# Destination rows for empty expert slots in the scatter back to token order: a larger DRAM staging tensor, a table of spare rows, and the index computation on VectorE

A Trainium2 kernel in raw Bass, reviewed for correctness before it was run.

## The reference

~~~python
import numpy as np
import jax
import jax.numpy as jnp
def _softmax(x, axis=-1):
    return jax.nn.softmax(x, axis=axis)
def _gelu(x):
    return jax.nn.gelu(x, approximate=True)
def _silu(x):
    return jax.nn.silu(x)
def _sigmoid(x):
    return jax.nn.sigmoid(x)
def _layernorm(x, axis=-1, eps=1e-05):
    m = jnp.mean(x, axis=axis, keepdims=True)
    v = jnp.var(x, axis=axis, keepdims=True)
    return (x - m) / jnp.sqrt(v + eps)
def _scatter_add(tgt, idx, src, axis=0):
    return tgt.at[idx].add(src)
def _segment_sum(src, seg, n):
    return jax.ops.segment_sum(src, seg, n)
kernel_name = 'mk_seq_preln_d1_jaxref_r8_cb44a8'
def setup_inputs(seed: int=0):
    np.random.seed(seed)
    _w = jnp.asarray
    def _L0_attn_setup():
        import jax, jax.numpy as jnp
        import numpy as np
        FEATS = 128
        HEAD = 16
        HEAD_DIM = FEATS // HEAD
        EPS = 1e-12
        def _l2norm(t):
            n = jnp.sqrt(jnp.sum(t * t, axis=-1, keepdims=True))
            return t / jnp.maximum(n, EPS)
        key = jax.random.key(seed)
        ks = jax.random.split(key, 10)
        s = 0.02
        inp = {'x': jax.random.normal(ks[0], (4, 256, FEATS), dtype=jnp.float32), 'Wq': jax.random.normal(ks[1], (FEATS, FEATS), dtype=jnp.float32) * s, 'bq': jnp.zeros((FEATS,), dtype=jnp.float32), 'Wk': jax.random.normal(ks[2], (FEATS, FEATS), dtype=jnp.float32) * s, 'bk': jnp.zeros((FEATS,), dtype=jnp.float32), 'Wv': jax.random.normal(ks[3], (FEATS, FEATS), dtype=jnp.float32) * s, 'bv': jnp.zeros((FEATS,), dtype=jnp.float32), 'Wo': jax.random.normal(ks[4], (FEATS, FEATS), dtype=jnp.float32) * s, 'bo': jnp.zeros((FEATS,), dtype=jnp.float32), 'm': jnp.full((HEAD,), 0.5, dtype=jnp.float32)}
        return inp
    _L0_attn_in = _L0_attn_setup()
    def _L0_ffn_setup():
        import jax, jax.numpy as jnp
        import numpy as np
        B, S, H = (2, 256, 128)
        N, F, SF, K = (16, 128, 512, 1)
        key = jax.random.key(seed)
        ks = jax.random.split(key, 7)
        std = 0.02
        return {'hidden_states': jax.random.normal(ks[0], (B, S, H), dtype=jnp.float32), 'router_w': jax.random.normal(ks[1], (N, H), dtype=jnp.float32) * std, 'gate_up_proj': jax.random.normal(ks[2], (N, H, 2 * F), dtype=jnp.float32) * std, 'down_proj': jax.random.normal(ks[3], (N, F, H), dtype=jnp.float32) * std, 'shared_gate_w': jax.random.normal(ks[4], (SF, H), dtype=jnp.float32) * std, 'shared_up_w': jax.random.normal(ks[5], (SF, H), dtype=jnp.float32) * std, 'shared_down_w': jax.random.normal(ks[6], (H, SF), dtype=jnp.float32) * std}
    _L0_ffn_in = _L0_ffn_setup()
    _d = {'L0_attn_x': _L0_attn_in['x'], 'L0_attn_Wq': _L0_attn_in['Wq'], 'L0_attn_bq': _L0_attn_in['bq'], 'L0_attn_Wk': _L0_attn_in['Wk'], 'L0_attn_bk': _L0_attn_in['bk'], 'L0_attn_Wv': _L0_attn_in['Wv'], 'L0_attn_bv': _L0_attn_in['bv'], 'L0_attn_Wo': _L0_attn_in['Wo'], 'L0_attn_bo': _L0_attn_in['bo'], 'L0_attn_m': _L0_attn_in['m'], 'L0_ffn_router_w': _L0_ffn_in['router_w'], 'L0_ffn_gate_up_proj': _L0_ffn_in['gate_up_proj'], 'L0_ffn_down_proj': _L0_ffn_in['down_proj'], 'L0_ffn_shared_gate_w': _L0_ffn_in['shared_gate_w'], 'L0_ffn_shared_up_w': _L0_ffn_in['shared_up_w'], 'L0_ffn_shared_down_w': _L0_ffn_in['shared_down_w']}
    _x0 = _d['L0_attn_x']
    _d['L0_attn_x'] = jax.random.normal(jax.random.fold_in(jax.random.key(seed), 1), (4, 1024, 128), dtype=_x0.dtype)
    del _x0
    return _d
def reference(L0_attn_x, L0_attn_Wq, L0_attn_bq, L0_attn_Wk, L0_attn_bk, L0_attn_Wv, L0_attn_bv, L0_attn_Wo, L0_attn_bo, L0_attn_m, L0_ffn_router_w, L0_ffn_gate_up_proj, L0_ffn_down_proj, L0_ffn_shared_gate_w, L0_ffn_shared_up_w, L0_ffn_shared_down_w):
    def _L0_attn_ref(x, Wq, bq, Wk, bk, Wv, bv, Wo, bo, m):
        import jax, jax.numpy as jnp
        import numpy as np
        FEATS = 128
        HEAD = 16
        HEAD_DIM = FEATS // HEAD
        EPS = 1e-12
        def _l2norm(t):
            n = jnp.sqrt(jnp.sum(t * t, axis=-1, keepdims=True))
            return t / jnp.maximum(n, EPS)
        b, n, f = x.shape
        def proj(W, bias):
            y = x @ W + bias
            return y.reshape(b, n, HEAD, HEAD_DIM).transpose(0, 2, 1, 3)
        q = _l2norm(proj(Wq, bq))
        k = _l2norm(proj(Wk, bk))
        v = proj(Wv, bv)
        sim = jnp.einsum('bhid,bhjd->bhij', q, k)
        sigma_m = jax.nn.sigmoid(m).reshape(1, HEAD, 1, 1)
        scaling = jnp.asarray(n, dtype=x.dtype) ** sigma_m
        attn = sim / scaling
        out = jnp.einsum('bhij,bhjd->bhid', attn, v)
        out = out.transpose(0, 2, 1, 3).reshape(b, n, f)
        return out @ Wo + bo
    def _L0_ffn_ref(hidden_states, router_w, gate_up_proj, down_proj, shared_gate_w, shared_up_w, shared_down_w):
        import jax, jax.numpy as jnp
        import numpy as np
        B, S, H = (2, 256, 128)
        N, F, SF, K = (16, 128, 512, 1)
        b, s, h = hidden_states.shape
        hidden = hidden_states.reshape(-1, h)
        t = hidden.shape[0]
        logits = hidden @ router_w.T
        top_vals, top_idx = jax.lax.top_k(logits, K)
        scores = jnp.full_like(logits, -jnp.inf)
        scores = scores.at[jnp.arange(t)[:, None], top_idx].set(top_vals)
        scores = jax.nn.sigmoid(scores.astype(jnp.float32)).astype(hidden.dtype)
        routed_in = hidden[None, :, :] * scores.T[:, :, None]
        gate_up = jnp.einsum('nth,nhf->ntf', routed_in, gate_up_proj)
        gate, up = jnp.split(gate_up, 2, axis=-1)
        routed_out = jnp.einsum('ntf,nfh->nth', up * jax.nn.silu(gate), down_proj)
        expert_sum = routed_out.sum(axis=0)
        shared = jax.nn.silu(hidden @ shared_gate_w.T) * (hidden @ shared_up_w.T) @ shared_down_w.T
        return (shared + expert_sum).reshape(b, s, h)
    x = L0_attn_x
    x = x + _L0_attn_ref(_layernorm(x, axis=-1), L0_attn_Wq, L0_attn_bq, L0_attn_Wk, L0_attn_bk, L0_attn_Wv, L0_attn_bv, L0_attn_Wo, L0_attn_bo, L0_attn_m)
    x = x + _L0_ffn_ref(_layernorm(x, axis=-1), L0_ffn_router_w, L0_ffn_gate_up_proj, L0_ffn_down_proj, L0_ffn_shared_gate_w, L0_ffn_shared_up_w, L0_ffn_shared_down_w)
    return x
_drawn_inputs = setup_inputs
def setup_inputs(seed=0):
    import zlib
    import numpy as np
    out = dict(_drawn_inputs(seed))
    spreads = {'L0_attn_bq': (0.0, 0.392),
     'L0_attn_bk': (0.0, 0.1),
     'L0_attn_bv': (0.0, 0.1),
     'L0_attn_bo': (0.0, 0.1),
     'L0_attn_m': (0.5, 0.6)}
    factors = {'L0_ffn_router_w': 8.0,
     'L0_ffn_gate_up_proj': 8.0,
     'L0_ffn_down_proj': 8.0,
     'L0_ffn_shared_gate_w': 4.85,
     'L0_ffn_shared_up_w': 4.812,
     'L0_ffn_shared_down_w': 4.825}
    for name, (base, spread) in spreads.items():
        noise = np.random.default_rng([zlib.crc32(name.encode()), seed]).standard_normal(out[name].shape)
        drawn = base * np.exp(spread * noise) if base else spread * noise
        out[name] = jnp.asarray(drawn.astype(out[name].dtype))
    for name, factor in factors.items():
        out[name] = (out[name] * factor).astype(out[name].dtype)
    return out
~~~

## The kernel before

This version failed with a data race:

~~~text
RaceCondition: Single-core race (core 0)
WRITE(y_rows) without proper synchronization with prior op WRITE(y_rows) that updates back to 32, but this WRITE only waited on back >= 0. Both are SDMA packets (numbered per (queue, engine) ring, over the whole run, in the order their producers registered them): prior is packets on SWDGE queue 0 (qPoolDynamic) engines 7,8,9,10,11,12,13,14,15 (#33 on engine 0); current is packets on SWDGE queue 0 (qPoolDynamic) engines 14,15 (#35 on engine 0): the two DMAs spray these bytes over their engines differently (or the simulator does not know which engine moves which byte of one of them, as for a DMA [cut]
Prior Instruction I-402 :  PL DMACopy out=[dt.float32@y_rows_set:[[128, 4097], [1, 128]]] in=[dt.float32@yg_set+128:[[6144, 128], [1, 128]], dt.int32@home_set+1:[[48, 128], [1, 1]], R[Pool_last_index_400]] queue=qPoolDynamic mode=Copy oob_is_err=True cce_op=AluOpType.bypass single_packet=False ant_dge_precooked=False  update:S[back]+=16
Current Instruction I-408 :  PL DMACopy out=[dt.float32@y_rows_set:[[128, 4097], [1, 128]]] in=[dt.float32@yg_set+384:[[6144, 128], [1, 128]], dt.int32@home_set+3:[[48, 128], [1, 1]], R[Pool_last_index_406]] queue=qPoolDynamic mode=Copy oob_is_err=True cce_op=AluOpType.bypass single_packet=False ant_dge_precooked=False  update:S[back]+=16
~~~

Parts that the change does not touch are left out, as marked.

~~~python
from contextlib import ExitStack
import numpy as np
import concourse.bass as bass
from concourse import mybir
ALU = mybir.AluOpType
ACT = mybir.ActivationFunctionType
AX = mybir.AxisListType
F32 = mybir.dt.float32
F32R = mybir.dt.float32r
I32 = mybir.dt.int32
P = 128
def build_block(nc, x, Wq, bq, Wk, bk, Wv, bv, Wo, bo, m, router_w, gate_up, down, shared_gate, shared_up,
                shared_down, out):
    B, S, D = x.shape
    HEADS = m.shape[0]
    HD = D // HEADS
    E, _, F2 = gate_up.shape
    F = F2 // 2
    SF = shared_gate.shape[0]
    T = B * S
    NT = T // P
    TB = S // P
    Q = 4
    NQ = NT // Q
    QB = TB // Q
    KC = SF // P
    NG = -(-(NT + E - 1) // Q)
    SLOT_TILES = NG * Q
    SLOTS = SLOT_TILES * P
    QKV = 3 * D
    W = D + 1
    QRING = 2
    RING = 3
    EPS = 1e-5
    EC = 4
    C1 = 4
    ZERO_LOADS = 8
    ZW = SLOT_TILES * W // ZERO_LOADS
    FINAL = (NQ - 2) // (NQ - C1 - 1)
    POOL_QUADS = 6
    assert D == P and F == P and QB == 2 and NG == 12 and KC == 4
    x_slots = nc.dram_tensor("x_slots", (SLOTS, W), F32, kind="Internal").ap()
    y_rows = nc.dram_tensor("y_rows", (1 + T, D), F32, kind="Internal").ap()
    x_rows = x.rearrange("b (j p) d -> p (b j) d", p=P)
    out_rows = out.rearrange("b (j p) d -> p (b j) d", p=P)
    with ExitStack() as ctx:
        def sb(name, shape, dt=F32):
            return ctx.enter_context(nc.sbuf_tensor(name, shape, dt))
        def sem(name):
            return ctx.enter_context(nc.semaphore(name))
        xres = sb("xres", [P, NT, D])
        h_rows = sb("h_rows", [P, NT, W])
        hT = sb("hT", [P, 2, T], F32R)
        st1 = sb("st1", [P, NT, 6])
        mv1 = sb("mv1", [P, NT, 2])
        rs1 = sb("rs1", [P, NT])
        nm2 = sb("nm2", [P, NT])
        st2 = sb("st2", [P, NT, 6])
        mv2 = sb("mv2", [P, NT, 2])
        rs2 = sb("rs2", [P, NT])
        w_o = sb("w_o", [P, D])
        ident = sb("ident", [P, P])
        before = sb("before", [P, P])
        ones = sb("ones", [P, P])
        eps_col = sb("eps_col", [P, 1])
        zero_col = sb("zero_col", [P, 1])
        rwT = sb("rwT", [P, 2, E], F32R)
        sgT = sb("sgT", [P, 2, SF], F32R)
        suT = sb("suT", [P, 2, SF], F32R)
        sdT = sb("sdT", [P, 2, KC * D], F32R)
        w_gu = sb("w_gu", [P, 2, E, F2], F32R)
        w_dn = sb("w_dn", [P, E, D])
        sg_act = sb("sg_act", [P, 2, 512])
        s_act = sb("s_act", [P, 2, 512])
        s_spl = sb("s_spl", [P, 2, 2, 512], F32R)
        yT = sb("yT", [P, 512])
        top = sb("top", [P, NT])
        score = sb("score", [P, NT])
        cnt = sb("cnt", [P, E])
        tot_i = sb("tot_i", [P, E], I32)
        til_i = sb("til_i", [P, E], I32)
        til = sb("til", [P, E])
        til_end = sb("til_end", [P, E])
        base = sb("base", [P, E])
        pos_f = sb("pos_f", [P, NT])
        pos = sb("pos", [P, NT], I32)
        eid_f = sb("eid_f", [1, SLOT_TILES])
        eid = sb("eid", [1, NG + 3, 2, Q], I32)
        rank_key = sb("rank_key", [P, NT, E])
        run_mask = sb("run_mask", [P, E, NT])
        tile_no = sb("tile_no", [1, SLOT_TILES, E])
        with ExitStack() as attention:
            def sb_a(name, shape, dt=F32):
                return attention.enter_context(nc.sbuf_tensor(name, shape, dt))
            w_raw = sb_a("w_raw", [P, 2, EC, F2])
            qkv = sb_a("qkv", [P, QRING, Q, QKV])
            sq = sb_a("sq", [P, Q, 2 * D])
            xT = sb_a("xT", [P, 2, Q * P])
            hT_raw = sb_a("hT_raw", [P, 2, Q * P])
            qT = sb_a("qT", [P, RING, Q * P])
            ss = sb_a("ss", [P, 2, Q, 2 * HEADS])
            rn = sb_a("rn", [P, 2, Q, 2 * HEADS])
            vkm = sb_a("vkm", [P, 2, D])
            wb = sb_a("wb", [P, 2, D])
            w_qkv = sb_a("w_qkv", [P, QKV])
            b_qkv = sb_a("b_qkv", [P, QKV])
            center = sb_a("center", [P, P])
            w_c = sb_a("w_c", [P, QKV])
            b_o = sb_a("b_o", [P, D])
            m_col = sb_a("m_col", [P, 1])
            m_tmp = sb_a("m_tmp", [P, 4])
            head_mask = sb_a("head_mask", [P, D])
            rw_in = sb_a("rw_in", [E, D])
            sg_in = sb_a("sg_in", [P, KC, D])
            su_in = sb_a("su_in", [P, KC, D])
            sd_in = sb_a("sd_in", [P, SF])
        xgT = sb("xgT", [P, 2, 2, Q * P], F32R)
        e_actT = sb("e_actT", [P, 2, Q * P])
        xg = sb("xg", [P, 2, Q, W])
        eg_act = sb("eg_act", [P, 2, Q, F])
        e_act = sb("e_act", [P, 2, Q, F])
        yg = sb("yg", [P, SLOT_TILES, D])
        home = sb("home", [P, SLOT_TILES], I32)
        key = sb("key", [P, NT, E])
        ktop = sb("ktop", [P, NT])
        hot = sb("hot", [P, E, NT])
        run = sb("run", [P, E, NT])
        past = sb("past", [1, SLOT_TILES, E])
        bank = [ctx.enter_context(nc.psum_tensor(f"bank{i}", [P, 512], F32)) for i in range(4)]
        pair = ctx.enter_context(nc.psum_tensor("quad_banks", [P, 4, 512], F32))
        ps_xT, ps_qy, ps_vk, ps_log = bank
        ps_yT, ps_y = bank[0], bank[1]
        ps_gT, ps_aT, ps_yg = bank[0], bank[1], bank[2]
        setup_bank = bank[3]
        ld_x = [sem(f"ld_x{c}") for c in range(NQ)]
        ld_we = [sem(f"ld_we{n}") for n in range(E // EC)]
        ld_wd, ld_m = sem("ld_wd"), sem("ld_m")
        ld_wa, ld_ws = sem("ld_wa"), sem("ld_ws")
        we_hi, we_lo = sem("we_hi"), sem("we_lo")
        k_ids = sem("k_ids")
        k_col, k_id, k_pool = sem("k_col"), sem("k_id"), sem("k_pool")
        z_done, zero_st = sem("z_done"), sem("zero_st")
        dch = sem("dch")
        ach = sem("ach")
        m_step = sem("m_step")
        var1, std1, rstd1 = sem("var1"), sem("std1"), sem("rstd1")
        center_rdy, wc_mm, wc_rdy, bo_add = sem("center_rdy"), sem("wc_mm"), sem("wc_rdy"), sem("bo_add")
        xT_mm, xT_sb = sem("xT_mm"), sem("xT_sb")
        qkv_mm, qkv_sb, sq_done, ss_done = sem("qkv_mm"), sem("qkv_sb"), sem("sq_done"), sem("ss_done")
        ssum, nrm, rn_rdy = sem("ssum"), sem("nrm"), sem("rn_rdy")
        v_rdy, q_rdy = sem("v_rdy"), sem("q_rdy")
        vk_mm, vkm_rdy, wb_mm, wb_rdy = sem("vk_mm"), sem("vkm_rdy"), sem("wb_mm"), sem("wb_rdy")
        qT_mm, qT_sb, y_mm, x1_rdy = sem("qT_mm"), sem("qT_sb"), sem("y_mm"), sem("x1_rdy")
        var2, std2, rstd2, h_rdy = sem("var2"), sem("std2"), sem("rstd2"), sem("h_rdy")
        su_mm, su_cp, su_lo, log_mm = sem("su_mm"), sem("su_cp"), sem("su_lo"), sem("log_mm")
        hT_hi_rdy, hT_rdy = sem("hT_hi_rdy"), sem("hT_rdy")
        top_rdy, score_rdy, hs_rdy, cnt_rdy, cnt_mm, pos_rdy, eid_rdy = (
            sem("top_rdy"), sem("score_rdy"), sem("hs_rdy"), sem("cnt_rdy"), sem("cnt_mm"), sem("pos_rdy"),
            sem("eid_rdy"))
        hs_pool, scat = sem("hs_pool"), sem("scat")
        s_gu_mm, s_silu, s_act_rdy, s_hi, s_spl_rdy, s_dn_mm = (
            sem("s_gu_mm"), sem("s_silu"), sem("s_act_rdy"), sem("s_hi"), sem("s_spl_rdy"), sem("s_dn_mm"))
        yT_sb, yT_mm, y_free = sem("yT_sb"), sem("yT_mm"), sem("y_free")
        xg_ld = [sem("xg_ld0"), sem("xg_ld1")]
        gT_mm, gT_sb, e_gu_mm, e_silu, e_act_rdy = (
            sem("gT_mm"), sem("gT_sb"), sem("e_gu_mm"), sem("e_silu"), sem("e_act_rdy"))
        gT_hi = sem("gT_hi")
        aT_mm, aT_sb, e_dn_mm, yg_rdy = sem("aT_mm"), sem("aT_sb"), sem("e_dn_mm"), sem("yg_rdy")
        home_rdy, back = sem("home_rdy"), sem("back")
        ld_y = sem("ld_y")
        fin, out_st = sem("fin"), sem("out_st")
        block = ctx.enter_context(nc.Block())
        def tiles(c):
            return range(Q * c, Q * c + Q)
        STEPS = NQ + 4
        SPLIT_STEPS = (1, 3, 5, 7)
        def live(c):
            return 0 <= c < NQ
        turns = [("x", 0)] + [(kind, c) for s in range(STEPS) for kind, c in (("h", s - 4), ("x", s + 1)) if live(c)]
        turn_no = {turn: n + 1 for n, turn in enumerate(turns)}
        def slots(dram, g):
            return dram[bass.ds(g * (Q * P), Q * P), :].rearrange("(j p) d -> p j d", p=P)
        def gate_up_banks(par):
            return pair[:, 2 * par:2 * par + 2, :].rearrange("p a (b n) -> p (a b) n", b=2)
        def over_groups(step, eng):
            step(0, 0, (0,))
            step(0, 1, (1, 0))
            step(1, 0, (2, 1, 0))
            step(1, 1, (3, 2, 1, 0))
            step(2, 0)
            step(2, 1)
            with eng.Fori(3, NG // 2) as i:
                step(i, 0)
                step(i, 1)
            step(NG // 2, 0, (3, 2, 1))
            step(NG // 2, 1, (3, 2))
            step(NG // 2 + 1, 0, (3,))
        @block.sync
        def _(sp):
            for c in range(NQ):
                sp.dma_start(xres[:, Q * c:Q * c + Q, :], x_rows[:, Q * c:Q * c + Q, :]).then_inc(ld_x[c], 16)
            sp.dma_start(sg_in[:], shared_gate.rearrange("(k f) h -> f k h", f=P)).then_inc(ld_ws, 16)
            sp.dma_start(su_in[:], shared_up.rearrange("(k f) h -> f k h", f=P)).then_inc(ld_ws, 16)
# ... lines 204 to 217 left out
            sp.dma_start(w_dn[:], down.rearrange("e f h -> f e h")).then_inc(ld_wd, 16)
            def load_group(g, par):
                sp.dma_start(xg[:, par], slots(x_slots, g)).then_inc(xg_ld[par], 16)
            def experts(i, par, stages=(3, 2, 1, 0)):
                g = i * 2 + par
                if 0 in stages:
                    if not (isinstance(i, int) and g < 2):
                        sp.wait_ge(gT_mm, g - 1)
                        sp.wait_ge(home_rdy, g - 1)
                    load_group(g, par)
            sp.wait_ge(scat, 16 * NT)
            over_groups(experts, sp)
            sp.wait_ge(back, 16 * SLOT_TILES)
            y_home = y_rows[1:1 + T, :].rearrange("(j p) d -> p j d", p=P)
            for c in range(NQ):
                sp.dma_start(h_rows[:, Q * c:Q * c + Q, 0:D], y_home[:, Q * c:Q * c + Q, :]).then_inc(ld_y, 16)
            for c in range(NQ):
                sp.wait_ge(fin, c + 1)
                sp.dma_start(out_rows[:, Q * c:Q * c + Q, :], xres[:, Q * c:Q * c + Q, :]).then_inc(out_st, 16)
            sp.wait_ge(out_st, 16 * NQ)
        @block.gpsimd
        def _(pool):
            g = nc.gpsimd
            g.memset(eps_col[:], EPS)
            g.memset(zero_col[:], 0.0).then_inc(k_col, 1)
            g.memset(ident[:], 0.0)
            g.memset(before[:], 1.0)
            g.memset(ones[:], 1.0)
            g.memset(head_mask[:], 1.0)
            g.memset(run_mask[:], 1.0)
            g.memset(w_raw[:, 1], 0.0).then_inc(z_done, 1)
            pool.wait_ge(z_done, 1)
            g.affine_select(out=ident[:], in_=ident[:], compare_op=ALU.not_equal, fill=1.0, base=0,
                            pattern=[[-1, P]], channel_multiplier=1).then_inc(k_id, 1)
            g.affine_select(out=before[:], in_=before[:], compare_op=ALU.is_gt, fill=0.0, base=0,
                            pattern=[[1, P]], channel_multiplier=-1)
            g.affine_select(out=head_mask[:], in_=head_mask[:], compare_op=ALU.is_ge, fill=0.0, base=0,
                            pattern=[[-HD, HEADS], [0, HD]], channel_multiplier=1).then_inc(k_pool, 1)
            g.affine_select(out=run_mask[:], in_=run_mask[:], compare_op=ALU.not_equal, fill=0.0, base=0,
                            pattern=[[0, E], [1, NT]], channel_multiplier=0)
            g.iota(h_rows[:, :, D], pattern=[[P, NT]], base=1, channel_multiplier=1,
                   allow_small_or_imprecise_dtypes=True).then_inc(k_ids, 1)
            g.iota(rank_key[:], pattern=[[0, NT], [-1, E]], base=E, channel_multiplier=0,
                   allow_small_or_imprecise_dtypes=True)
            g.iota(tile_no[:], pattern=[[1, SLOT_TILES], [0, E]], base=0, channel_multiplier=0,
                   allow_small_or_imprecise_dtypes=True)
            pool.wait_ge(k_pool, 1)
            g.affine_select(out=head_mask[:], in_=head_mask[:], compare_op=ALU.is_ge, fill=0.0, base=HD - 1,
                            pattern=[[HD, HEADS], [0, HD]], channel_multiplier=-1).then_inc(k_pool, 1)
            def scale_heads(c, col, r_col, done):
                pool.wait_ge(rn_rdy, c + 1)
                v = qkv[:, c % QRING, :, col:col + D].rearrange("p j (n d) -> p j n d", d=HD)
                r = rn[:, c % 2, :, r_col:r_col + HEADS].unsqueeze(3).broadcast_to([P, Q, HEADS, HD])
                g.tensor_tensor(v, v, r, ALU.mult).then_inc(done, 1)
            def add_bo(c):
                if c == 0:
                    pool.wait_ge(ld_wa, 16 * 8)
                pool.wait_ge(var1, c + 1)
                pool.wait_ge(xT_mm, turn_no["x", c])
                r = xres[:, Q * c:Q * c + Q, :]
                g.tensor_tensor(r, r, b_o[:].unsqueeze(1).broadcast_to([P, Q, D]), ALU.add).then_inc(bo_add, 1)
            def hT_lo(c):
                pool.wait_ge(hT_hi_rdy, c + 1)
                g.tensor_tensor(hT[:, 1, 512 * c:512 * c + 512], hT_raw[:, c % 2],
                                hT[:, 0, 512 * c:512 * c + 512].bitcast(F32), ALU.subtract).then_inc(hT_rdy, 1)
            def split_lo(n):
                e = slice(n * EC, n * EC + EC)
                pool.wait_ge(we_hi, n + 1)
                g.tensor_tensor(w_gu[:, 1, e, :], w_raw[:, n % 2], w_gu[:, 0, e, :].bitcast(F32), ALU.subtract
                                ).then_inc(we_lo, 1)
            for s in range(STEPS):
                if live(s - 1):
                    scale_heads(s - 1, 2 * D, HEADS, v_rdy)
                    scale_heads(s - 1, 0, 0, q_rdy)
                    add_bo(s - 1)
                if live(s - 4):
                    hT_lo(s - 4)
                if s in SPLIT_STEPS:
                    split_lo(SPLIT_STEPS.index(s))
            pool.wait_ge(score_rdy, 1)
            pool.wait_ge(xT_mm, 2 * NQ)
            for c in range(POOL_QUADS):
                t = slice(Q * c, Q * c + Q)
                g.tensor_tensor(h_rows[:, t, 0:D], h_rows[:, t, 0:D], score[:, t].unsqueeze(2).broadcast_to([P, Q, D]), ALU.mult
                                ).then_inc(hs_pool, 1)
            pool.wait_ge(zero_st, 16 * ZERO_LOADS)
            pool.wait_ge(pos_rdy, 1)
            pool.wait_ge(k_ids, 1)
            for t in range(NT):
                if t < Q * POOL_QUADS:
                    pool.wait_ge(hs_pool, t // Q + 1)
                else:
                    pool.wait_ge(hs_rdy, t - Q * POOL_QUADS + 1)
                g.indirect_dma_start(out=x_slots, out_offset=bass.IndirectOffsetOnAxis(ap=pos[:, t:t + 1], axis=0),
                                     in_=h_rows[:, t, :], in_offset=None).then_inc(scat, 16)
            for g_no in range(NG):
                pool.wait_ge(home_rdy, g_no + 1)
                pool.wait_ge(yg_rdy, g_no + 1)
                for n in range(Q * g_no, Q * g_no + Q):
                    g.indirect_dma_start(out=y_rows, out_offset=bass.IndirectOffsetOnAxis(ap=home[:, n:n + 1], axis=0),
                                         in_=yg[:, n, :], in_offset=None).then_inc(back, 16)
        @block.scalar
        def _(act):
            a = nc.scalar
            act.dma_start(m_col[:], m.unsqueeze(1).broadcast_to([HEADS, HD])).then_inc(ld_m, 16)
            for dst, src in ((w_qkv[:, 0:D], Wq), (w_qkv[:, D:2 * D], Wk), (w_qkv[:, 2 * D:QKV], Wv),
                             (b_qkv[:, 0:D], bq.partition_broadcast(P)), (b_qkv[:, D:2 * D], bk.partition_broadcast(P)),
                             (b_qkv[:, 2 * D:QKV], bv.partition_broadcast(P)),
                             (b_o[:], bo.partition_broadcast(P)), (w_o[:], Wo)):
                act.dma_start(dst, src).then_inc(ld_wa, 16)
            act.wait_ge(ld_m, 16)
            act.wait_ge(k_col, 1)
            a.activation(m_tmp[:, 0:1], m_col[:], ACT.Exp, bias=zero_col[:], scale=-1.0).then_inc(ach, 1)
            act.wait_ge(m_step, 1)
            a.activation(m_tmp[:, 3:4], m_tmp[:, 2:3], ACT.Exp, bias=zero_col[:],
                         scale=-float(np.log(S))).then_inc(ach, 1)
            def std(dst, mv, var, done, c):
                t = slice(Q * c, Q * c + Q)
                act.wait_ge(var, c + 1)
                a.activation(dst[:, t], mv[:, t, 1], ACT.Sqrt, bias=eps_col[:], scale=1.0).then_inc(done, 1)
            def norm_h(c):
                act.wait_ge(rstd2, c + 1)
# ... lines 340 to 435 left out
            def shared(lo, hi):
# ... lines 437 to 451 left out
                yT_copy(hi - 1)
            def experts(i, par, stages=(3, 2, 1, 0)):
                g = i * 2 + par
                if 1 in stages:
                    act.wait_ge(e_gu_mm, g)
                    a.activation(eg_act[:, (par - 1) % 2], gate_up_banks((par - 1) % 2)[:, :, 0:F],
                                 ACT.Silu).then_inc(e_silu, 1)
                if 0 in stages:
                    act.wait_ge(gT_mm, g + 1)
                    a.copy(xgT[:, par, 0], ps_gT[:]).then_inc(gT_hi, 1)
                if 3 in stages:
                    act.wait_ge(e_dn_mm, g - 2)
                    a.copy(yg[:, bass.ds((g - 3) * Q, Q), :], ps_yg[:].rearrange("p (j d) -> p j d", d=D)
                           ).then_inc(yg_rdy, 1)
            shared(0, C1)
# ... lines 467 to 469 left out
        def _(dve):
# ... lines 471 to 490 left out
            def h_scales(c):
                t = slice(Q * c, Q * c + Q)
                dve.wait_ge(std2, c + 1)
                link(v.reciprocal(rs2[:, t], rs2[:, t]))
                v.scalar_tensor_tensor(out=nm2[:, t], in0=mv2[:, t, 0], scalar=-1.0, in1=rs2[:, t], op0=ALU.mult,
                                       op1=ALU.mult).then_inc(rstd2, 1)
            def take_qkv(c):
                dve.wait_ge(rstd1, c + 1)
# ... lines 499 to 501 left out
                for j, t in enumerate(tiles(c)):
                    if j % 2 == 0:
                        dve.wait_ge(qkv_mm, 2 * c + j // 2 + 1)
                    last = v.scalar_tensor_tensor(out=qkv[:, c % QRING, j, :], in0=pair[:, j, 0:QKV],
                                                  scalar=rs1[:, t:t + 1], in1=b_qkv[:], op0=ALU.mult, op1=ALU.add)
                    if j % 2:
                        last.then_inc(qkv_sb, 1)
            def head_sums(c):
                dve.wait_ge(sq_done, c + 1)
                if c >= 2:
                    dve.wait_ge(nrm, c - 1)
                v.tensor_reduce(ss[:, c % 2], sq[:].rearrange("p j (n d) -> p j n d", d=HD), AX.X, ALU.add
                                ).then_inc(ss_done, 1)
                dve.wait_ge(ss_done, c + 1)
# ... lines 516 to 519 left out
            def mask_vk(b):
                dve.wait_ge(vk_mm, QB * (b + 1))
                if b >= 2:
                    dve.wait_ge(wb_mm, b - 1)
                v.tensor_tensor(vkm[:, b % 2], ps_vk[:, 0:D], head_mask[:], ALU.mult).then_inc(vkm_rdy, 1)
            def add_attn(c):
                dve.wait_ge(y_mm, c + 1)
                dve.wait_ge(bo_add, c + 1)
                r = xres[:, Q * c:Q * c + Q, :]
                v.tensor_tensor(r, ps_qy[:].rearrange("p (j d) -> p j d", d=D), r, ALU.add).then_inc(x1_rdy, 1)
                dve.wait_ge(x1_rdy, c + 1)
                stats(c, st2, mv2, var2)
# ... lines 532 to 536 left out
            def act_shared(c, k):
                dve.wait_ge(s_silu, c * KC + k + 1)
                if not (isinstance(c, int) and c == 0 and k < 2):
                    dve.wait_ge(s_spl_rdy, c * KC + k - 1)
                v.tensor_tensor(s_act[:, k % 2], pair[:, 2 * (k % 2) + 1], sg_act[:, k % 2], ALU.mult
                                ).then_inc(s_act_rdy, 1)
            def lo_shared(c, k):
# ... lines 544 to 546 left out
            dve.wait_ge(k_id, 1)
            v.tensor_scalar(center[:], ident[:], -1.0 / D, None, ALU.add).then_inc(center_rdy, 1)
            dve.wait_ge(ach, 1)
            link(v.tensor_scalar(m_tmp[:, 1:2], m_tmp[:, 0:1], 1.0, None, ALU.add))
            v.reciprocal(m_tmp[:, 2:3], m_tmp[:, 1:2]).then_inc(m_step, 1)
            dve.wait_ge(ach, 2)
            dve.wait_ge(k_pool, 2)
            link(v.tensor_scalar(head_mask[:], head_mask[:], m_tmp[:, 3:4], None, ALU.mult))
            x_stats(0)
            x_scales(0)
# ... lines 557 to 584 left out
            dve.wait_ge(top_rdy, 1)
            link(v.tensor_tensor(key[:], logits, top[:].unsqueeze(2).broadcast_to([P, NT, E]), ALU.is_equal))
            link(v.tensor_tensor(key[:], key[:], rank_key[:], ALU.mult))
            link(v.tensor_reduce(ktop[:], key[:], AX.X, ALU.max))
            link(v.tensor_tensor(hot[:].rearrange("p e t -> p t e"), key[:],
                                 ktop[:].unsqueeze(2).broadcast_to([P, NT, E]), ALU.is_equal))
            v.tensor_reduce(cnt[:], hot[:], AX.X, ALU.add).then_inc(cnt_rdy, 1)
            link(v.tensor_tensor_scan(run[:].rearrange("p e t -> p (e t)"), run_mask[:].rearrange("p e t -> p (e t)"),
                                      hot[:].rearrange("p e t -> p (e t)"), 0.0, ALU.mult, ALU.add))
            act_shared(0, 2)
            lo_shared(0, 1)
            dve.wait_ge(cnt_mm, 1)
            link(v.tensor_scalar(tot_i[:], ps_vk[:, 32:32 + E], float(P - 1), None, ALU.add))
            link(v.tensor_scalar(til_i[:], tot_i[:], P.bit_length() - 1, None, ALU.logical_shift_right))
            link(v.tensor_copy(til[:], til_i[:]))
            link(v.tensor_tensor_scan(til_end[:], ones[:, 0:E], til[:], 0.0, ALU.mult, ALU.add))
            link(v.tensor_tensor(base[:], til_end[:], til[:], ALU.subtract))
            link(v.tensor_scalar(base[:], base[:], float(P), -1.0, ALU.mult, ALU.add))
            link(v.tensor_tensor(base[:], ps_vk[:, 0:E], base[:], ALU.add))
            link(v.tensor_tensor(run[:], run[:], base[:].unsqueeze(2).broadcast_to([P, E, NT]), ALU.add))
            link(v.tensor_tensor(run[:], run[:], hot[:], ALU.mult))
            link(v.tensor_reduce(pos_f[:], run[:].rearrange("p e t -> p t e"), AX.X, ALU.add))
            v.tensor_copy(pos[:], pos_f[:]).then_inc(pos_rdy, 1)
            act_shared(0, 3)
            lo_shared(0, 2)
            link(v.tensor_tensor(past[:], til_end[0:1, :].unsqueeze(1).broadcast_to([1, SLOT_TILES, E]), tile_no[:],
                                 ALU.is_le))
            link(v.tensor_reduce(eid_f[:], past[:], AX.X, ALU.add))
            v.tensor_scalar(eid[:, 3:NG + 3, 0], eid_f[:].rearrange("o (g j) -> o g j", j=Q), float(E - 1), float(D), ALU.min,
                            ALU.mult).then_inc(eid_rdy, 1)
            v.tensor_scalar(eid[:, 1:NG + 1, 1], eid_f[:].rearrange("o (g j) -> o g j", j=Q), float(E - 1), float(D), ALU.min,
                            ALU.mult).then_inc(eid_rdy, 1)
            def add_shared(c):
                dve.wait_ge(yT_mm, c + 1)
                r = xres[:, bass.ds(c * Q, Q), :]
                v.tensor_tensor(r, ps_y[:].rearrange("p (j d) -> p j d", d=D), r, ALU.add).then_inc(y_free, 1)
            def add_experts(c):
                r = xres[:, bass.ds(c * Q, Q), :]
                v.tensor_tensor(r, r, h_rows[:, bass.ds(c * Q, Q), 0:D], ALU.add).then_inc(fin, 1)
            def shared(lo, hi, first=False):
                if lo > 0:
                    act_shared(lo, 0)
                    for k in range(1, KC):
                        act_shared(lo, k)
                        lo_shared(lo, k - 1)
                with dve.Fori(lo + 1, hi) as c:
                    act_shared(c, 0)
                    lo_shared(c - 1, KC - 1)
                    act_shared(c, 1)
                    lo_shared(c, 0)
                    act_shared(c, 2)
                    lo_shared(c, 1)
                    add_shared(c - 1)
                    act_shared(c, 3)
                    lo_shared(c, 2)
                    if first:
                        dve.wait_ge(ld_y, 16 * NQ)
                        dve.wait_ge(y_free, c + 1)
                        for n in range(FINAL):
                            add_experts((c - (lo + 1)) * FINAL + n)
                lo_shared(hi - 1, KC - 1)
                add_shared(hi - 1)
            def experts(i, par, stages=(3, 2, 1, 0)):
                g = i * 2 + par
                if 1 in stages:
                    dve.wait_ge(e_silu, g)
                    v.tensor_tensor(e_act[:, (par - 1) % 2], gate_up_banks((par - 1) % 2)[:, :, F:F2],
                                    eg_act[:, (par - 1) % 2], ALU.mult).then_inc(e_act_rdy, 1)
                if 0 in stages:
                    dve.wait_ge(xg_ld[par], (i + 1) * 16)
                    v.tensor_copy(home[:, bass.ds(g * Q, Q)], xg[:, par, :, D]).then_inc(home_rdy, 1)
                    dve.wait_ge(gT_hi, g + 1)
                    v.tensor_tensor(xgT[:, par, 1], ps_gT[:], xgT[:, par, 0].bitcast(F32), ALU.subtract
                                    ).then_inc(gT_sb, 1)
                if 2 in stages:
                    dve.wait_ge(aT_mm, g - 1)
                    v.tensor_copy(e_actT[:, par], ps_aT[:]).then_inc(aT_sb, 1)
            shared(0, C1)
            over_groups(experts, dve)
            shared(C1, NQ, first=True)
            dve.wait_ge(y_free, NQ + 1)
            for c in range(FINAL * (NQ - C1 - 1), NQ):
                add_experts(c)
        @block.tensor
        def _(pe):
            te = nc.tensor
            pe.wait_ge(k_id, 1)
            def center_weights():
                pe.wait_ge(center_rdy, 1)
                pe.wait_ge(ld_wa, 16 * 8)
                te.matmul(pair[:, 0, 0:QKV], center[:], w_qkv[:], start=True, stop=True).then_inc(wc_mm, 1)
            def turn(src, kind, c):
                n = turn_no[kind, c]
                if kind == "x":
                    pe.wait_ge(ld_x[c], 16)
                else:
                    pe.wait_ge(h_rdy, c + 1)
                if n > 1:
                    pe.wait_ge(xT_sb, n - 1)
                for j, t in enumerate(tiles(c)):
                    last = te.transpose(ps_xT[:, P * j:P * j + P], src[:, t, 0:D], ident[:])
                last.then_inc(xT_mm, 1)
            def project(c):
                if c == 0:
                    pe.wait_ge(wc_rdy, 1)
                pe.wait_ge(xT_sb, turn_no["x", c])
                for j in range(Q):
                    if j % 2 == 0 and c >= 1:
                        pe.wait_ge(qkv_sb, 2 * (c - 1) + j // 2 + 1)
                    last = te.matmul(pair[:, j, 0:QKV], xT[:, c % 2, P * j:P * j + P], w_c[:], start=True, stop=True)
                    if j % 2:
                        last.then_inc(qkv_mm, 1)
            def v_by_k(c):
# ... lines 698 to 705 left out
            def fold_wo(b):
                pe.wait_ge(vkm_rdy, b + 1)
                te.matmul(ps_vk[:, D:2 * D], vkm[:, b % 2], w_o[:], start=True, stop=True).then_inc(wb_mm, 1)
            def turn_q(c):
                pe.wait_ge(q_rdy, c + 1)
# ... lines 711 to 717 left out
            def attend(c):
# ... lines 719 to 722 left out
                for j in range(Q):
                    last = te.matmul(ps_qy[:, P * j:P * j + P], qT[:, c % RING, P * j:P * j + P], wb[:, c // QB % 2],
                                     start=True, stop=True)
                last.then_inc(y_mm, 1)
            def split_product(out, lhs, rhs):
                te.matmul(out, lhs[:, 0], rhs[:, 0], start=True, stop=False)
                te.matmul(out, lhs[:, 0], rhs[:, 1], start=False, stop=False)
                return te.matmul(out, lhs[:, 1], rhs[:, 0], start=False, stop=True)
            def route(c):
                pe.wait_ge(hT_rdy, c + 1)
# ... lines 733 to 747 left out
            def gate_up_shared(c, k):
                n = c * KC + k
                if not (isinstance(c, int) and n < 2):
                    pe.wait_ge(s_act_rdy, n - 1)
                h = hT[:, :, bass.ds(c * 512, 512)]
                split_product(pair[:, 2 * (k % 2)], sgT[:, :, P * k:P * k + P], h)
                split_product(pair[:, 2 * (k % 2) + 1], suT[:, :, P * k:P * k + P], h).then_inc(s_gu_mm, 1)
# ... lines 755 to 792 left out
            pe.wait_ge(cnt_rdy, 1)
            te.matmul(ps_vk[:, 0:E], before[:], cnt[:], start=True, stop=True)
            te.matmul(ps_vk[:, 32:32 + E], ones[:], cnt[:], start=True, stop=True).then_inc(cnt_mm, 1)
            gate_up_shared(0, 3)
            down_shared(0, 1)
# ... lines 798 to 823 left out
            def columns(g, which):
                _, vals = nc.values_load_multi_w_load_instructions(
                    eid_flat[0:1, bass.ds((g * 2 + which) * Q, Q)], engines=(mybir.EngineType.PE,), min_val=0,
                    max_val=(E - 1) * D,
                    skip_runtime_bounds_check_because="VectorE made them as D * min(a count of experts, E - 1)")
# ... lines 829 to 831 left out
            dn_cols = w_dn[:].rearrange("p e c -> p (e c)")
            def experts(i, par, stages=(3, 2, 1, 0)):
                g = i * 2 + par
                if 1 in stages:
                    cols = columns(g, 1)
                    pe.wait_ge(gT_sb, g)
                    for j in range(Q):
                        mm = split_product(gate_up_banks((par - 1) % 2)[:, j, :],
                                           xgT[:, (par - 1) % 2, :, P * j:P * j + P],
                                           gu_cols[:, :, bass.ds(cols[j] * 2, F2)])
                    mm.then_inc(e_gu_mm, 1)
                if 0 in stages:
                    pe.wait_ge(xg_ld[par], (i + 1) * 16)
                    if not (isinstance(g, int) and g == 0):
                        pe.wait_ge(gT_sb, g)
                    for j in range(Q):
                        mm = te.transpose(ps_gT[:, P * j:P * j + P], xg[:, par, j, 0:D], ident[:])
                    mm.then_inc(gT_mm, 1)
                if 3 in stages:
# ... lines 851 to 854 left out
                    for j in range(Q):
                        mm = te.matmul(ps_yg[:, P * j:P * j + P], e_actT[:, (par - 3) % 2, P * j:P * j + P],
                                       dn_cols[:, bass.ds(cols[j], D)], start=True, stop=True)
                    mm.then_inc(e_dn_mm, 1)
                if 2 in stages:
# ... lines 860 to 862 left out
                    for j in range(Q):
                        mm = te.transpose(ps_aT[:, P * j:P * j + P], e_act[:, par, j, :], ident[:])
                    mm.then_inc(aT_mm, 1)
            shared(0, C1)
# ... lines 867 to 871 left out
_INS = ["L0_attn_x", "L0_attn_Wq", "L0_attn_bq", "L0_attn_Wk", "L0_attn_bk", "L0_attn_Wv", "L0_attn_bv", "L0_attn_Wo",
        "L0_attn_bo", "L0_attn_m", "L0_ffn_router_w", "L0_ffn_gate_up_proj", "L0_ffn_down_proj",
        "L0_ffn_shared_gate_w", "L0_ffn_shared_up_w", "L0_ffn_shared_down_w"]
def kernel(**inputs):
# ... lines 876 to 879 left out
    args = [nc.dram_tensor(name, a.shape, F32, kind="ExternalInput").ap() for name, a in arrays.items()]
    out = nc.dram_tensor("out", arrays["L0_attn_x"].shape, F32, kind="ExternalOutput").ap()
# ... lines 882 to 884 left out
~~~

## The change

The expert outputs sit in padded slots and are scattered back to `y_rows` by one indirect DMA per slot tile. Every empty slot used to carry index 0, so separate DMAs wrote the same row. `y_rows` now has one spare row per slot after the token rows. GpSimd builds a table `free_row` of those row numbers, and VectorE adds the table entry to the index wherever the loaded id is 0, so all scatters can be in flight together without sharing a row.

~~~diff
--- before.py
+++ after.py
@@ -39,9 +39,9 @@
     FINAL = (NQ - 2) // (NQ - C1 - 1)
     POOL_QUADS = 6
     assert D == P and F == P and QB == 2 and NG == 12 and KC == 4
     x_slots = nc.dram_tensor("x_slots", (SLOTS, W), F32, kind="Internal").ap()
-    y_rows = nc.dram_tensor("y_rows", (1 + T, D), F32, kind="Internal").ap()
+    y_rows = nc.dram_tensor("y_rows", (1 + T + SLOTS, D), F32, kind="Internal").ap()
     x_rows = x.rearrange("b (j p) d -> p (b j) d", p=P)
     out_rows = out.rearrange("b (j p) d -> p (b j) d", p=P)
     with ExitStack() as ctx:
         def sb(name, shape, dt=F32):
@@ -86,8 +86,9 @@
         pos = sb("pos", [P, NT], I32)
         eid_f = sb("eid_f", [1, SLOT_TILES])
         eid = sb("eid", [1, NG + 3, 2, Q], I32)
         rank_key = sb("rank_key", [P, NT, E])
+        free_row = sb("free_row", [P, SLOT_TILES])
         run_mask = sb("run_mask", [P, E, NT])
         tile_no = sb("tile_no", [1, SLOT_TILES, E])
         with ExitStack() as attention:
             def sb_a(name, shape, dt=F32):
@@ -120,8 +121,9 @@
         eg_act = sb("eg_act", [P, 2, Q, F])
         e_act = sb("e_act", [P, 2, Q, F])
         yg = sb("yg", [P, SLOT_TILES, D])
         home = sb("home", [P, SLOT_TILES], I32)
+        away = sb("away", [P, SLOT_TILES])
         key = sb("key", [P, NT, E])
         ktop = sb("ktop", [P, NT])
         hot = sb("hot", [P, E, NT])
         run = sb("run", [P, E, NT])
@@ -165,9 +167,9 @@
         gT_mm, gT_sb, e_gu_mm, e_silu, e_act_rdy = (
             sem("gT_mm"), sem("gT_sb"), sem("e_gu_mm"), sem("e_silu"), sem("e_act_rdy"))
         gT_hi = sem("gT_hi")
         aT_mm, aT_sb, e_dn_mm, yg_rdy = sem("aT_mm"), sem("aT_sb"), sem("e_dn_mm"), sem("yg_rdy")
-        home_rdy, back = sem("home_rdy"), sem("back")
+        away_rdy, home_rdy, back = sem("away_rdy"), sem("home_rdy"), sem("back")
         ld_y = sem("ld_y")
         fin, out_st = sem("fin"), sem("out_st")
         block = ctx.enter_context(nc.Block())
         def tiles(c):
@@ -256,8 +258,10 @@
             g.affine_select(out=run_mask[:], in_=run_mask[:], compare_op=ALU.not_equal, fill=0.0, base=0,
                             pattern=[[0, E], [1, NT]], channel_multiplier=0)
             g.iota(h_rows[:, :, D], pattern=[[P, NT]], base=1, channel_multiplier=1,
                    allow_small_or_imprecise_dtypes=True).then_inc(k_ids, 1)
+            g.iota(free_row[:], pattern=[[P, SLOT_TILES]], base=1 + T, channel_multiplier=1,
+                   allow_small_or_imprecise_dtypes=True).then_inc(k_ids, 1)
             g.iota(rank_key[:], pattern=[[0, NT], [-1, E]], base=E, channel_multiplier=0,
                    allow_small_or_imprecise_dtypes=True)
             g.iota(tile_no[:], pattern=[[1, SLOT_TILES], [0, E]], base=0, channel_multiplier=0,
                    allow_small_or_imprecise_dtypes=True)
@@ -301,9 +305,9 @@
                 g.tensor_tensor(h_rows[:, t, 0:D], h_rows[:, t, 0:D], score[:, t].unsqueeze(2).broadcast_to([P, Q, D]), ALU.mult
                                 ).then_inc(hs_pool, 1)
             pool.wait_ge(zero_st, 16 * ZERO_LOADS)
             pool.wait_ge(pos_rdy, 1)
-            pool.wait_ge(k_ids, 1)
+            pool.wait_ge(k_ids, 2)
             for t in range(NT):
                 if t < Q * POOL_QUADS:
                     pool.wait_ge(hs_pool, t // Q + 1)
                 else:
@@ -651,16 +655,21 @@
                     v.tensor_tensor(e_act[:, (par - 1) % 2], gate_up_banks((par - 1) % 2)[:, :, F:F2],
                                     eg_act[:, (par - 1) % 2], ALU.mult).then_inc(e_act_rdy, 1)
                 if 0 in stages:
                     dve.wait_ge(xg_ld[par], (i + 1) * 16)
-                    v.tensor_copy(home[:, bass.ds(g * Q, Q)], xg[:, par, :, D]).then_inc(home_rdy, 1)
+                    here = bass.ds(g * Q, Q)
+                    v.scalar_tensor_tensor(out=away[:, here], in0=xg[:, par, :, D], scalar=0.0, in1=free_row[:, here],
+                                           op0=ALU.is_equal, op1=ALU.mult).then_inc(away_rdy, 1)
+                    dve.wait_ge(away_rdy, g + 1)
+                    v.tensor_tensor(home[:, here], xg[:, par, :, D], away[:, here], ALU.add).then_inc(home_rdy, 1)
                     dve.wait_ge(gT_hi, g + 1)
                     v.tensor_tensor(xgT[:, par, 1], ps_gT[:], xgT[:, par, 0].bitcast(F32), ALU.subtract
                                     ).then_inc(gT_sb, 1)
                 if 2 in stages:
                     dve.wait_ge(aT_mm, g - 1)
                     v.tensor_copy(e_actT[:, par], ps_aT[:]).then_inc(aT_sb, 1)
             shared(0, C1)
+            dve.wait_ge(k_ids, 2)
             over_groups(experts, dve)
             shared(C1, NQ, first=True)
             dve.wait_ge(y_free, NQ + 1)
             for c in range(FINAL * (NQ - C1 - 1), NQ):
~~~

## The check

The check is the build for the chip, then a run in the instruction-level simulator with its race detector on. The run must end, and the outputs must be finite and agree with the reference within bounds. The ways it can end:

A. it passes
B. a data race: two accesses to the same memory (SBUF, PSUM or DRAM) that nothing orders, a PSUM bank conflict among them
C. a semaphore race: a wait that different increments can meet, or an increment or clear that is not ordered with a wait and can change what the wait sees
D. deadlock or hang: instructions wait on each other for ever, whether the build finds the cycle, the simulator stops, or the run times out
E. NaN or inf turns up in an output or on the way
F. wrong values: finite, but they differ from the reference by more than the check allows
G. a read of memory that was never written or still holds another tile's data, or an access out of bounds
H. the build refuses the kernel: no space, an operand or instruction that the hardware rules do not allow, or a check of the builder such as low-precision accumulation
I. the chip stops the program with an error

## The review, before the run

Constants: T = 4096, NT = 32, E = 16, NG = 12, SLOT_TILES = 48, SLOTS = 6144.

**Do the scatters still collide?** The old report names tile 1 against tile 3, not tile 0 against tile 1. Each static pattern covers all of `y_rows`, so the detector must use the actual rows. The collision was on row 0, the id of an empty slot.
- Token ids are 1 + 128t + p, which gives 1..4096, each in one slot.
- `free_row` is 4097 + 128·tile + p, which gives 4097..10240, all distinct.
- `y_rows` has 1 + 4096 + 6144 = 10241 rows, so the last index, 10240, is in bounds.
- Column `j` of group `g` in `xg` matches `bass.ds(g * Q, Q)` in `free_row`, `away` and `home`.

No two DMAs, and no two partitions of one DMA, now share a row. Row 0 is never written. `y_home` reads only rows 1..4096, after `sp.wait_ge(back, 16 * SLOT_TILES)`.

**Index arithmetic.** `(id is_equal 0.0) mult free_row` gives 0 or the spare row, and adding the id gives the index. The zero stores make empty ids exactly 0.0. All values are integers below 2^24, so fp32 and the int32 write are exact.

**`away`.** The Trainium skill's VectorE page warns that a same-engine read after write needs a semaphore. The code has one: `.then_inc(away_rdy, 1)`, then `dve.wait_ge(away_rdy, g + 1)`. Stage 0 runs g = 0, 1, 2, 3, 4, 5, then 6..11 in `Fori(3, 6)`. That is 12 increments, in order, one per wait. No column is reused.

**`free_row`.** GpSimd writes it and adds the second `k_ids`. VectorE waits for 2 before `over_groups`. The scatter wait moved from 1 to 2, so it still covers the `h_rows` id column. Total increments are 2, so neither wait can be met early.

**`xg` reuse.** There are now two VectorE readers of the id column. The first finishes before the second issues, and the second raises `home_rdy`. SP reloads only after `home_rdy >= g - 1` and `gT_mm >= g - 1`. This is safe.

**`home`.** GpSimd waits `home_rdy >= g_no + 1` and `yg_rdy >= g_no + 1`. Neither `home` nor `yg` columns are rewritten.

**SBUF space.** The permanent tensors come to about 150,888 bytes per partition. The attention scope adds about 55,828 and the expert scope about 58,912. The peak is about 209,800, against the about 208 KiB that the skill's SBUF page leaves usable. It fits with about 3 KB to spare.

**Aliasing.** `free_row` shifts both scopes alike. `away` moves `key`, `ktop`, `hot`, `run` and `past` by 192 bytes.
- `away` lands on `rw_in`, which the old `key` already overlapped. VectorE writes `away` well after `key`.
- `key` still covers `rw_in` and `sg_in`. `hot` and `run` still cover the weight inputs `sg_in`, `su_in` and `sd_in`. No new kind of overlap appears.

**Deadlock.** The `k_ids` increments come early in GpSimd's stream. `away_rdy` is raised by the instruction just before its wait. No cycle is added.

**Build rules.** Both inputs of each new instruction start at partition 0. An immediate in `scalar_tensor_tensor` and several `bass.ds` operands in one instruction are already in use. Fp32 to int32 output is also already in use. The visible list comes to about 99 semaphores.

**Final adds.** FINAL = 2, so the loop c = 5, 6, 7 covers quads 0..5 and the tail covers 6 and 7. `fin` reaches 8. `y_free` must reach NQ + 1 = 9 while `add_shared` gives 8, so one increment has to lie in lines not shown. The change leaves that count alone.

**Least trust.** The old run stopped at the fourth scatter, so its report says nothing about the later groups, the `ld_y` reload or the final comparison. By reading, the reload of `h_rows` is safe, because SP waited for `scat` and for all of `back`. A fault there would be an old one.

Chances: A 0.85, B 0.05, C 0.01, D 0.02, E 0.005, F 0.03, G 0.01, H 0.02, I 0.005.

Forecast: A.

## The result

The version passed the check.

## Why

**Shared rows.** The old report names two indirect DMAs that write `y_rows`. Their index operands are `home_set+1` and `home_set+3`, and their data starts at `yg_set+128` and `yg_set+384`. With 128 values per tile, these are columns n = 1 and n = 3 of the first group. No scatter waits for an earlier one to land, and the only destination that valid ids share is row 0, the id of an empty slot.

The new version adds no wait between scatters. It changes the rows:
- Tokens go to 1..4096, one slot each.
- An empty slot goes to `base=1 + T` + 128·tile + p, which runs from 4097 to 10240, one row per slot.

No row is named twice, across DMAs or inside one. Every scatter still names the whole of `y_rows` as its `out`, yet the detector is silent. The pass therefore agrees with a detector that compares the rows actually written, and with row 0 as the cause.

**Bounds.** `(1 + T + SLOTS, D)` gives 10241 rows, so 10240 is the last legal index. It is always used: 4096 tokens over 16 experts fill at most 32 + 15 = 47 tiles, so all of tile 47 is empty. A tensor one row shorter would put the last slot out of bounds, and the DMA carries `oob_is_err=True` (not run).

**The index.** The `is_equal`/`mult` step gives 0 or the spare row, and the second instruction adds the id. All values are whole numbers below 2^24, so fp32 holds them exactly before the int32 write. The test needs empty ids to be exactly 0.0; `pool.wait_ge(zero_st, 16 * ZERO_LOADS)` puts the zero stores, which lie in lines left out, before the token scatter.

**`away`.** VectorE writes it and reads it in the next instruction. `dve.wait_ge(away_rdy, g + 1)` orders the two. Stage 0 runs for g = 0..5 unrolled and 6..11 in the loop, so there are twelve increments for twelve waits. Without the wait, the add could read stale bytes (not run).

**`xg`.** Its id column now has two VectorE readers, and `home_rdy` is raised by the second. SP reloads the buffer for group g after `sp.wait_ge(home_rdy, g - 1)`, which means groups 0 to g - 2 are done, and g - 2 was the last user of that half. Raising `home_rdy` on the first instruction would let the reload start while the second may still be reading, and the scatter's `home_rdy` wait would no longer cover the write of `home`, though the scatter also waits for `yg_rdy` (not run).

**`free_row`.** GpSimd's second `k_ids` increment marks it done. `dve.wait_ge(k_ids, 2)` stands before `over_groups`. The scatter's own wait moved to 2, the total of the two increments, so it still covers the id column of `h_rows`.

**Space and aliasing.** By the review's sum the peak is about 209,800 bytes per partition of about 208 KiB. The build accepted it. `away` lies over `rw_in`, bytes the old `key` also covered.

**Not settled.** The old run ended at its first race, so it says nothing of later accesses; only the new pass covers them. The exact SBUF margin is not printed. The printed `add_shared` calls give eight `y_free` increments against a wait for nine; the run's end shows that the ninth arrives, not where it comes from. Other routings were not run, though the uniqueness argument does not depend on the routing.

## On a chip

The Trainium skill's page "DMA: Bandwidth & Descriptors" says that nothing orders DMAs across the 16 engines and that indices must be unique within one indirect scatter; the scatters now name no row twice, within one DMA or across them, so the order in which their writes land should not matter. Nothing shown ran on a chip, so real timing and the rest of the kernel's synchronisation there remain open.

## The review in hindsight

The forecast was right. The deciding step was to read the old report as a conflict over actual rows: "The collision was on row 0, the id of an empty slot." It then counted both row ranges, 1..4096 and 4097..10240, against the 10241 rows of the tensor, which shows both that no row is shared and that none is out of range.

The second useful step was to follow the index instruction by instruction: twelve `away_rdy` increments for twelve waits, and `home_rdy` on the later of the two readers of `xg`. The aliasing check of `away` also holds: summing the scopes puts `away` inside `rw_in`, which the old `key` already covered.

It was careful to say that the old run proves nothing after its first race, and it named that as the place of least trust.

## What to carry to other kernels

When a scatter pads with one dummy index that is in bounds, every padded slot writes the same row, and DMAs in flight together then race on it even if nobody reads that row. Giving each padded slot its own row removes the sharing; semaphore waits between the DMAs would order them but would leave the index repeated inside one DMA. If rows are added, check that the largest index is below the new row count. When one instruction becomes two, check that the completion increment comes with the last read and the last write that its waiters rely on, and put a semaphore wait between the two if the second reads what the first wrote.
